# A change to a kernel

A Trainium2 kernel in raw Bass. Each change is traced through the code before it is run; then its result is given, and at the end why.

## The inputs

The reference program's inputs, by name, type and shape:

~~~text
x: float32 [8, 128, 512]
ctx_4096: float32 [8, 128, 512]
mask_Bx1x4096_ff1: float32 [8, 1, 512]
L0_xattn_Wq: float32 [64, 128]
L0_xattn_bq: float32 [64]
L0_xattn_Wk: float32 [64, 128]
L0_xattn_bk: float32 [64]
L0_xattn_Wv: float32 [64, 128]
L0_xattn_bv: float32 [64]
L0_xattn_Wo: float32 [128, 64]
L0_xattn_bo: float32 [128]
L0_ffn_gate_w: float32 [16, 512]
L0_ffn_bias: float32 [16]
L0_ffn_Wg: float32 [16, 256, 512]
L0_ffn_Wu: float32 [16, 256, 512]
L0_ffn_Wd: float32 [16, 512, 256]
L0_ffn_Sg: float32 [256, 512]
L0_ffn_Su: float32 [256, 512]
L0_ffn_Sd: float32 [512, 256]
L1_xattn_Wq: float32 [512, 512]
L1_xattn_bq: float32 [512]
L1_xattn_Wk: float32 [512, 512]
L1_xattn_bk: float32 [512]
L1_ffn_W: float32 [512, 512]
L1_ffn_bias: float32 [512]
L1_ffn_calib_min: float32 [512]
L1_ffn_calib_max: float32 [512]
L2_xattn_Wq: float32 [512, 512]
L2_xattn_Wk: float32 [512, 128]
L2_xattn_Wv: float32 [512, 128]
L2_xattn_Wo: float32 [512, 512]
L2_ffn_A: float32 [8, 16, 512]
L2_ffn_B: float32 [8, 512, 16]
L2_ffn_Wr: float32 [8, 512]
L2_ffn_br: float32 [8]
L3_ffn_gate_w: float32 [512, 8]
L3_ffn_up_w: float32 [512, 1024]
L3_ffn_down_w: float32 [1024, 512]
L3_ffn_fc1_w: float32 [512, 256]
L3_ffn_fc2_w: float32 [256, 512]
L3_ffn_expert_w: float32 [256, 256]
L3_ffn_ln_gamma: float32 [512]
L3_ffn_ln_beta: float32 [512]
~~~

## The kernel

This version passes the check below. Parts that the changes do not touch are left out, as marked.

~~~python
import concourse.bass as bass
from concourse import mybir
from contextlib import ExitStack
F32 = mybir.dt.float32
F32R = mybir.dt.float32r
BF16 = mybir.dt.bfloat16
ALU = mybir.AluOpType
ACT = mybir.ActivationFunctionType
AX = mybir.AxisListType
P = 128
B = 8
D = 512
NC = D // P
T = B * P
# ... lines 15 to 18 left out
RAW = 2048
LN_EPS = 1e-5
class Core:
    def __init__(self, nc, ctx, dram):
        self.nc, self.ctx, self.dram, self.sems = nc, ctx, dram, []
# ... lines 24 to 29 left out
        self.rs = [ctx.enter_context(nc.sbuf_tensor(f"rstd_{i}", [P, B], F32)) for i in range(2)]
        self.next = 0
        self.raw = ctx.enter_context(nc.sbuf_tensor("raw", [P, 2, RAW], F32))
        self.upcoming = []
        self.psum = ctx.enter_context(nc.psum_tensor("banks", [P, 8, BANK], F32))
    def sem(self, name):
        self.sems.append(self.nc.alloc_semaphore(name=name))
        return self.sems[-1]
    def prefetch(self, sp, name, sources=None):
        sources = self.upcoming if sources is None else sources
        if sources:
            prefetched = self.sem(f"{name}_prefetched")
            for i, src in enumerate(sources):
                sp.dma_start(self.raw[:, i, 0:src.shape[1]], src).then_inc(prefetched, 16)
            sp.wait_ge(prefetched, 16 * len(sources))
# ... lines 45 to 55 left out
def sbuf(nc, scope, name, shape, dt=F32):
    return scope.enter_context(nc.sbuf_tensor(name, shape, dt))
class Norm:
    def __init__(self, core, scope, name, stat=None, mv=None, rs=None):
        self.core = core
# ... lines 61 to 86 left out
    def dve(self, dve, b):
        self.stats(dve, b, self.core.x[:, b, :])
# ... lines 89 to 95 left out
def load_inputs_in(core, lay):
    nc = core.nc
    ahead = Ahead(core, lay, "in")
# ... lines 99 to 129 left out
class NormTurned:
    def __init__(self, core, scope, name, hi, lo, bank=0, rows=2):
        self.core, self.hi, self.lo, self.first_bank, self.rows = core, hi, lo, bank, rows
        self.xn = sbuf(core.nc, scope, f"{name}_turn_xn", [P, rows, D])
        self.xn_ready = core.sem(f"{name}_xn_ready")
        self.turned = core.sem(f"{name}_turned")
# ... lines 136 to 141 left out
    def act(self, act, batches=range(B)):
        for b in batches:
            act.wait_ge(self.turned, b + 1)
            act.copy(self.tile(self.hi, b), self.bank(b)).then_inc(self.hi_ready, 1)
# ... lines 146 to 154 left out
    def dve(self, dve, batches=range(B)):
        for b in batches:
            if b >= self.rows:
                dve.wait_ge(self.turned, b - self.rows + 1)
            dve.tensor_scalar(self.xn[:, b % self.rows, :], self.core.x[:, b, :], self.core.mean(b),
                              self.core.rstd(b), ALU.subtract, ALU.mult)\
               .then_inc(self.xn_ready, 1)
            if b >= 1:
                self.rest(dve, b - 1)
            if b == B - 1:
                self.rest(dve, b)
# ... lines 166 to 169 left out
class Weights:
    def __init__(self, core, name, pieces):
        self.core, self.name, self.pieces, self.raw = core, name, pieces, core.raw
# ... lines 173 to 175 left out
    def load(self, sp):
        for i, (src, _, _) in enumerate(self.pieces):
            if i >= 2:
                sp.wait_ge(self.lo_ready, i - 1)
                sp.dma_start(self.raw[:, i % 2, 0:src.shape[1]], src).then_inc(self.loaded[i % 2], 16)
    def prefetch(self, sp, sources=None):
        sp.wait_ge(self.lo_ready, len(self.pieces))
        self.core.prefetch(sp, self.name, sources)
# ... lines 184 to 225 left out
def l0_attention(core):
    nc, dram, ps = core.nc, core.dram, core.psum
    scale = float(A0_DH) ** -0.5
    with ExitStack() as lay:
# ... lines 230 to 239 left out
        with ExitStack() as part:
# ... lines 241 to 243 left out
            xn = sbuf(nc, part, "a0_xn", [P, 2, D])
# ... lines 245 to 254 left out
            ahead = Ahead(core, part, "a0")
# ... lines 256 to 292 left out
            def key_mask(eng, b, ready, before):
                eng.tensor_scalar(mask_of(b), mask_of(b), 0.0, cols[:, C_MASKC:C_MASKC + 1], ALU.is_gt,
                                  ALU.mult).then_inc(ready, 1)
# ... lines 296 to 304 left out
            with nc.Block() as block:
# ... lines 306 to 346 left out
                def _(act):
# ... lines 348 to 361 left out
                    def take_out(u):
# ... lines 363 to 365 left out
                        act.copy(osb[:, u % 2, :], ps[:, V_BANK, :]).then_inc(o_ready, 1)
# ... lines 367 to 387 left out
                def _(dve):
                    def normalise(b):
                        if b >= 2:
                            dve.wait_ge(proj_done, A0_GROUPS * (b - 1))
                        dve.tensor_scalar(xn[:, b % 2, :], core.x[:, b, :], core.mean(b),
                                          core.rstd(b), ALU.subtract, ALU.mult).then_inc(xn_ready, 1)
                    def stack(u):
# ... lines 395 to 402 left out
                        dve.scalar_tensor_tensor(out=kf[:, u % 2, :], in0=ps[:, K_BANK, :],
                                                 scalar=cols[:, C_BK + g:C_BK + g + 1],
                                                 in1=mask_of(b), op0=ALU.add,
                                                 op1=ALU.mult).then_inc(kf_ready, 1)
# ... lines 407 to 425 left out
                    def divide(u):
# ... lines 427 to 430 left out
                        dve.tensor_tensor(
# ... lines 432 to 435 left out
                            ALU.mult).then_inc(on_ready, 1)
                    def maximum(s):
                        dve.wait_ge(scores_done, s + 1)
                        dve.tensor_reduce(
# ... lines 440 to 442 left out
                            AX.X, ALU.max, negate=True).then_inc(max_ready, 1)
                    def lower(s):
# ... lines 445 to 473 left out
                    for b in range(B):
                        dve.wait_ge(out_done, b + 1)
                        dve.scalar_tensor_tensor(out=tmp[:, b % 2, :], in0=ps[:, OUT_BANK + b % 2, :],
                                                 scalar=cols[:, C_BO:C_BO + 1], in1=out_mask[:, b, :],
                                                 op0=ALU.add, op1=ALU.mult).then_inc(tmp_ready, 1)
# ... lines 479 to 598 left out
F0_E, F0_TOPK, F0_I = 16, 4, 256
F0_ALL = F0_E + 1
F0_IC = F0_I // P
F0_HALF = T // 2
F0_GU = NC * 2 * F0_I
F0_JOBS = 2 * F0_IC
FIRST = 0
# ... lines 606 to 612 stand in the diff
        hi = sbuf(nc, lay, "f0_xn_hi", [P, NC, T], F32R)
        lo = sbuf(nc, lay, "f0_xn_lo", [P, NC, T], F32R)
        turned = NormTurned(core, lay, "f0", hi, lo, bank=4, rows=B)
        ahead = Ahead(core, lay, "f0")
        gate = sbuf(nc, lay, "f0_gate", [P, NC, F0_E])
        gate_hi = sbuf(nc, lay, "f0_gate_hi", [P, NC, F0_E], F32R)
# ... lines 619 to 628 stand in the diff
        top = sbuf(nc, lay, "f0_top", [P, B, 8])
        top_at = sbuf(nc, lay, "f0_top_at", [P, B, 8], mybir.dt.uint32)
        pick = sbuf(nc, lay, "f0_pick", [P, B, F0_TOPK, F0_E])
        chosen = sbuf(nc, lay, "f0_chosen", [P, B + 1, F0_E], BF16)
        weight = sbuf(nc, lay, "f0_weight", [P, B, F0_TOPK])
        total = sbuf(nc, lay, "f0_total", [P, B])
        more = sbuf(nc, lay, "f0_more", [P, F0_E, B])
        tiles = sbuf(nc, lay, "f0_tiles", [P, F0_E])
# ... lines 637 to 641 left out
        slot = sbuf(nc, lay, "f0_slot", [P, F0_PICKS])
        slot_u = sbuf(nc, lay, "f0_slot_u", [P, F0_PICKS], mybir.dt.uint32)
        slot_tile = sbuf(nc, lay, "f0_slot_tile", [P, F0_PICKS], mybir.dt.uint32)
        slot_row = sbuf(nc, lay, "f0_slot_row", [P, F0_PICKS], mybir.dt.uint32)
        past = sbuf(nc, lay, "f0_past", [P, F0_TILES, F0_E])
        owner_f = sbuf(nc, lay, "f0_owner_f", [P, F0_TILES])
        owner = sbuf(nc, lay, "f0_owner", [P, F0_TILES], mybir.dt.uint32)
# ... lines 649 to 655 stand in the diff
        gu_lo = sbuf(nc, lay, "f0_gu_lo", [P, NC, 2, F0_I], F32R)
        dn_hi = sbuf(nc, lay, "f0_dn_hi", [P, F0_IC, D], F32R)
        dn_lo = sbuf(nc, lay, "f0_dn_lo", [P, F0_IC, D], F32R)
        sil = sbuf(nc, lay, "f0_sil", [P, 2, F0_HALF])
        z = sbuf(nc, lay, "f0_z", [P, 2, F0_HALF])
        z_hi = sbuf(nc, lay, "f0_z_hi", [P, F0_IC, T], F32R)
        z_lo = sbuf(nc, lay, "f0_z_lo", [P, F0_IC, T], F32R)
        def flat(w):
# ... lines 664 to 677 stand in the diff
        before_ready = core.sem("f0_before_ready")
        logits_done = core.sem("f0_logits_done")
# ... lines 680 to 683 left out
        owner_ready, sent_ready = core.sem("f0_owner_ready"), core.sem("f0_sent_ready")
        tokens_done, token_ready = core.sem("f0_tokens_done"), core.sem("f0_token_ready")
        gu_hi_ready, gu_lo_ready = core.sem("f0_gu_hi_ready"), core.sem("f0_gu_lo_ready")
        dn_hi_ready, dn_lo_ready = core.sem("f0_dn_hi_ready"), core.sem("f0_dn_lo_ready")
        gu_done = core.sem("f0_gu_done")
# ... lines 689 to 706 stand in the diff
            return w[:, :, :].rearrange("p c n -> p (c n)")
        def job_place(j):
            half, ic = divmod(j, F0_IC)
            return ic, slice(half * F0_HALF, (half + 1) * F0_HALF)
        with nc.Block() as block:
            @block.sync
            def _(sp):
                sp.dma_start(gate[:, :, :], dram["f0_gate"]).then_inc(loaded, 16)
                sp.dma_start(bias[:, :], dram["f0_bias"]).then_inc(loaded, 16)
                sp.dma_start(const[:, :], dram["f0_const"]).then_inc(loaded, 16)
                sp.dma_start(before_f[:, :], dram["f0_before"]).then_inc(loaded, 16)
                for b in range(B):
# ... lines 719 to 750 stand in the diff
                    ic, cols = job_place(j)
                    act.wait_ge(gu_done, j + 1)
# ... lines 753 to 756 left out
                    if j == 0:
                        act.copy(flat_dn(dn_hi), dn).then_inc(dn_hi_ready, 1)
                    act.wait_ge(z_ready, j + 1)
                    act.copy(z_hi[:, ic, cols], z[:, j % 2, :]).then_inc(z_hi_ready, 1)
                def tile_x(t):
                    act.wait_ge(t_turned, t + 1)
                    if t >= 2:
                        act.wait_ge(t_gu_done, t - 1)
# ... lines 765 to 774 stand in the diff
                    if t >= 2:
# ... lines 776 to 781 stand in the diff
                act.copy(gate_hi[:, :, :], gate[:, :, :]).then_inc(gate_hi_ready, 1)
                turned.act(act, range(2, B))
                for h in range(HALVES):
                    act.wait_ge(logits_done, h + 1)
                    act.copy(logit[:, h * HT:(h + 1) * HT], ps[0:F0_E, LOGITS - h, :]).then_inc(logit_ready, 1)
# ... lines 787 to 790 left out
                for j in range(1, F0_JOBS):
                    job(j)
# ... lines 793 to 806 stand in the diff
                pool.tensor_copy(before[:, :], before_f[:, :]).then_inc(before_ready, 1)
                pool.wait_ge(gu_hi_ready, 1)
                pool.tensor_tensor(flat(gu_lo), gu, flat(gu_hi).bitcast(F32), ALU.subtract).then_inc(gu_lo_ready, 1)
                for j in range(F0_JOBS):
# ... lines 811 to 813 left out
                                       ALU.subtract).then_inc(z_lo_ready, 1)
                    if j == 0:
# ... lines 816 to 837 stand in the diff
                def gated(j):
                    dve.wait_ge(sil_ready, j + 1)
                    if j >= 2:
                        dve.wait_ge(z_lo_ready, j - 1)
                    dve.tensor_tensor(z[:, j % 2, :], sil[:, j % 2, :], ps[:, 2 * (j % 2) + 1, :],
                                      ALU.mult).then_inc(z_ready, 1)
                def add(b):
                    dve.wait_ge(y_done, b + 1)
                    dve.tensor_tensor(core.x[:, b, :], ps[:, Y_BANK + b % Y_BANKS, :], core.x[:, b, :],
                                      ALU.add).then_inc(y_added, 1)
                steps = 0
                def after(instruction):
                    nonlocal steps
                    steps += 1
                    instruction.then_inc(step, 1)
                    dve.wait_ge(step, steps)
                def choose():
# ... lines 855 to 857 left out
                    for b in range(B):
                        ins = dve.max(top[:, b, :], score[:, b, :])
                    after(ins)
                    for b in range(B):
                        ins = dve.max_index(top_at[:, b, :], top[:, b, :], score[:, b, :])
# ... lines 863 to 867 left out
                    with nc.allow_low_precision("a sum of zeros and at most one 1"):
                        dve.tensor_reduce(chosen[:, 0:B, :], pick[:, :, :, :].rearrange("p b k e -> p b e k"),
                                          AX.X, ALU.add).then_inc(chosen_ready, 1)
# ... lines 871 to 876 left out
                def put():
# ... lines 878 to 890 left out
                    dve.tensor_tensor(past[:, :, :], tile_no.unsqueeze(2).broadcast_to([P, F0_TILES, F0_E]),
                                      ends[:, :].unsqueeze(1).broadcast_to([P, F0_TILES, F0_E]), ALU.is_ge)
                    after(dve.tensor_tensor(picked[:, :, :, :], pick[:, :, :, :],
                                            place[:, :, :].unsqueeze(2).broadcast_to([P, B, F0_TOPK, F0_E]),
                                            ALU.mult))
                    dve.tensor_reduce(owner_f[:, :], past[:, :, :], AX.X, ALU.add)
                    after(dve.tensor_reduce(slot[:, :], picked[:, :, :, :].rearrange("p b k e -> p (b k) e"),
# ... lines 898 to 903 stand in the diff
                def send(b):
                    n = slice(b * F0_TOPK, (b + 1) * F0_TOPK)
                    dve.tensor_tensor(at_row[:, n, :], slot_row[:, n].unsqueeze(2).broadcast_to([P, F0_TOPK, P]),
                                      slot_no.unsqueeze(1).broadcast_to([P, F0_TOPK, P]), ALU.is_equal)
                    after(dve.tensor_tensor(
# ... lines 909 to 925 stand in the diff
                    dve.tensor_tensor(t_x_lo[:, t % 2, :, :],
                                      ps[:, X_BANK + t % 2, :].rearrange("p (c s) -> p c s", c=NC),
                                      t_x_hi[:, t % 2, :, :].bitcast(F32), ALU.subtract).then_inc(t_x_lo_ready, 1)
                def tile_z(t):
# ... lines 930 to 932 left out
                    dve.tensor_tensor(t_z[:, t % 2, :], t_sil[:, t % 2, :], ps[:, GU_BANK + t % 2, F0_I:],
                                      ALU.mult).then_inc(t_z_ready, 1)
                def tile_zt(t):
                    dve.wait_ge(t_z_turned, t + 1)
                    if t >= 2:
                        dve.wait_ge(t_y_done, t - 1)
# ... lines 939 to 949 stand in the diff
                                  ALU.subtract).then_inc(gate_lo_ready, 1)
                turned.dve(dve, range(HB, B))
# ... lines 952 to 961 left out
                    add(b)
                tokens()
# ... lines 964 to 992 stand in the diff
                    ic, cols = job_place(j)
                    if j >= 2:
# ... lines 995 to 1002 left out
                def down():
                    pe.wait_ge(dn_lo_ready, 1)
                    for b in range(B):
                        if b % HB == 0:
                            pe.wait_ge(z_lo_ready, F0_IC * (b // HB + 1))
                        if b >= Y_BANKS:
                            pe.wait_ge(y_added, b - Y_BANKS + 1)
# ... lines 1010 to 1039 left out
                def tokens():
                    for n in range(F0_PICKS):
                        if n % F0_TOPK == 0:
                            pe.wait_ge(sent_ready, n // F0_TOPK + 1)
# ... lines 1044 to 1047 left out
                def tile_turn(t):
                    pe.wait_ge(t_rows_loaded[t % F0_BUFS], 16 * (t // F0_BUFS + 1))
# ... lines 1050 to 1055 left out
                def tile_gu(t):
                    pe.wait_ge(t_gu_lo_ready, t + 1)
# ... lines 1058 to 1065 left out
                    mm.then_inc(t_gu_done, 1)
# ... lines 1067 to 1074 left out
                def tile_down(t):
                    pe.wait_ge(t_dn_loaded[t % F0_BUFS], 16 * (t // F0_BUFS + 1))
                    pe.wait_ge(t_zt_ready, t + 1)
                    if t >= 2:
                        pe.wait_ge(t_y_ready, t - 1)
# ... lines 1080 to 1082 left out
                    mm.then_inc(t_y_done, 1)
# ... lines 1084 to 1094 left out
                pe.wait_ge(y_added, B)
# ... lines 1096 to 1106 left out
def l1_attention(core):
    nc, dram, ps = core.nc, core.dram, core.psum
    scale = float(D) ** -0.5
    with ExitStack() as lay:
        hi = sbuf(nc, lay, "a1_xn_hi", [P, NC, T], F32R)
        lo = sbuf(nc, lay, "a1_xn_lo", [P, NC, T], F32R)
        turned = NormTurned(core, lay, "a1", hi, lo)
# ... lines 1114 to 1137 left out
        ahead = Ahead(core, lay, "a1")
# ... lines 1139 to 1149 left out
        with nc.Block() as block:
# ... lines 1151 to 1160 left out
            def _(act):
# ... lines 1162 to 1177 left out
                def attn_hi(half):
# ... lines 1179 to 1181 left out
                    act.copy(at_hi[:, :], ps[:, T_BANK, :]).then_inc(at_hi_ready, 1)
# ... lines 1183 to 1272 left out
            def _(dve):
# ... lines 1274 to 1280 left out
                def maxima(half):
                    cols = slice(half * HB, (half + 1) * HB)
                    dve.wait_ge(scores_done, half + 1)
                    dve.tensor_reduce(negmax[:, cols], ps[:, S_BANK, :].rearrange("p (b k) -> p b k", b=HB),
                                      AX.X, ALU.max, negate=True).then_inc(negmax_ready, 1)
# ... lines 1286 to 1295 left out
                def add(half):
                    dve.wait_ge(inv_ready, half + 1)
                    for i in range(HB):
                        b = half * HB + i
                        dve.wait_ge(y_done, b + 1)
                        dve.scalar_tensor_tensor(out=core.x[:, b, :], in0=ps[:, 6 + b % 2, :],
                                                 scalar=inv[:, b:b + 1], in1=core.x[:, b, :],
                                                 op0=ALU.mult, op1=ALU.add).then_inc(x_ready, 1)
# ... lines 1304 to 1324 left out
ROUND = 1.5 * 2.0 ** 23
def l1_ffn(core):
    nc, dram, ps = core.nc, core.dram, core.psum
    with ExitStack() as lay:
# ... lines 1329 to 1338 left out
        xn = sbuf(nc, lay, "f1_xn", [P, B, D])
# ... lines 1340 to 1351 left out
        ahead = Ahead(core, lay, "f1")
# ... lines 1353 to 1364 left out
        with nc.Block() as block:
# ... lines 1366 to 1448 left out
            def _(dve):
                steps = 0
                def after(instruction):
                    nonlocal steps
                    steps += 1
                    instruction.then_inc(step, 1)
                    dve.wait_ge(step, steps)
                dve.tensor_scalar(negmean[:, :], core.means(), -1.0, None, ALU.mult).then_inc(negmean_ready, 1)
                def weights():
# ... lines 1458 to 1460 left out
                    for m in range(NC):
                        ins = dve.tensor_scalar(wide[:, m, :], wide[:, m, :], rs[:, m:m + 1], None, ALU.mult)
                    ins.then_inc(wide_ready, 1)
                    after(dve.reciprocal(rs_inv[:, :], rs[:, :]))
                    for m in range(NC):
                        ins = dve.tensor_scalar(wr[:, m, :], w[:, m, :], rs_inv[:, m:m + 1], ROUND,
# ... lines 1467 to 1470 left out
                def clip(half):
                    for b in range(half * HB, (half + 1) * HB):
# ... lines 1473 to 1477 left out
                        ins = dve.tensor_reduce(mxm[:, b:b + 1], xn[:, b, :], AX.X, ALU.max)
# ... lines 1479 to 1548 left out
def l2_project(core, q_st, k_st, v):
    nc, dram, ps = core.nc, core.dram, core.psum
    with ExitStack() as part:
        hi = sbuf(nc, part, "a2_xn_hi", [P, NC, T], F32R)
        lo = sbuf(nc, part, "a2_xn_lo", [P, NC, T], F32R)
        turned = NormTurned(core, part, "a2", hi, lo)
# ... lines 1555 to 1586 left out
        def stack_tile(n, i):
            kind, half, m = jobs[n]
            rows = slice(half * HT, (half + 1) * HT)
            return k_st[:, i, rows] if kind == "k" else q_st[:, m * A2_REP + i, rows]
        with nc.Block() as block:
# ... lines 1592 to 1606 left out
            def _(act):
# ... lines 1608 to 1612 left out
                def stacks(n):
                    for i in (0, 2):
                        act.wait_ge(stack_done, 4 * n + i + 1)
                        if jobs[n][0] == "k":
                            ins = act.activation(stack_tile(n, i), ps[:, 4 + i, :], ACT.Identity,
                                                 bias=ones_row[:, 0:1], scale=1.0)
                        else:
                            ins = act.copy(stack_tile(n, i), ps[:, 4 + i, :])
# ... lines 1621 to 1640 left out
            def _(dve):
# ... lines 1642 to 1646 left out
                def stacks(n):
                    for i in (1, 3):
                        dve.wait_ge(stack_done, 4 * n + i + 1)
                        if jobs[n][0] == "k":
                            ins = dve.tensor_scalar(stack_tile(n, i), ps[:, 4 + i, :], ones_row[:, 0:1],
                                                    None, ALU.add)
                        else:
                            ins = dve.tensor_copy(stack_tile(n, i), ps[:, 4 + i, :])
# ... lines 1655 to 1674 left out
            def _(pe):
                def project(n):
                    kind, half, m = jobs[n]
# ... lines 1678 to 1688 left out
                def stacks(n):
                    kind = jobs[n][0]
# ... lines 1691 to 1722 left out
def l2_attend(core, q_st, k_st, v):
    nc, dram, ps = core.nc, core.dram, core.psum
    scale = float(A2_DH) ** -0.5
    with ExitStack() as part:
# ... lines 1727 to 1729 left out
        on = sbuf(nc, part, "a2_on", [P, 2, A2_KV, A2_REP, A2_DH])
# ... lines 1731 to 1739 left out
        ahead = Ahead(core, part, "a2")
# ... lines 1741 to 1757 left out
        with nc.Block() as block:
# ... lines 1759 to 1792 left out
            def _(dve):
# ... lines 1794 to 1815 left out
                def maximum(s):
                    dve.wait_ge(scores_done, s + 1)
                    tiles = slice(A2_REP * (s % 2), A2_REP * (s % 2 + 1))
# ... lines 1819 to 1822 left out
                def lower(s):
                    b, pair = batch_pair(s)
                    dve.wait_ge(max_turned, s + 1)
                    tiles = q_st[:, pair * A2_REP:(pair + 1) * A2_REP, rows_of(b)]
# ... lines 1827 to 1935 left out
def l2_ffn(core):
    nc, dram, ps = core.nc, core.dram, core.psum
    with ExitStack() as lay:
        hi = sbuf(nc, lay, "f2_xn_hi", [P, NC, T], F32R)
        lo = sbuf(nc, lay, "f2_xn_lo", [P, NC, T], F32R)
        turned = NormTurned(core, lay, "f2", hi, lo)
# ... lines 1942 to 1948 left out
        weight = sbuf(nc, lay, "f2_weight", [P, B, F2_H])
# ... lines 1950 to 1957 left out
        ahead = Ahead(core, lay, "f2")
# ... lines 1959 to 1967 left out
        LOW_BANK, G_BANK, T_BANK, Y_BANK = 2, 4, 6, 0
# ... lines 1969 to 1972 left out
        with nc.Block() as block:
# ... lines 1974 to 2006 left out
            def _(pe):
# ... lines 2008 to 2015 left out
                def lower(h):
# ... lines 2017 to 2047 left out
                def after(instruction):
                    nonlocal steps
                    steps += 1
                    instruction.then_inc(step, 1)
                    dve.wait_ge(step, steps)
# ... lines 2053 to 2087 left out
def l3_attention(core):
    nc, dram, ps = core.nc, core.dram, core.psum
    scale = float(P) ** -0.5
    with ExitStack() as lay:
# ... lines 2092 to 2101 left out
        xn = sbuf(nc, lay, "a3_xn", [P, 2, D])
# ... lines 2103 to 2111 left out
        ahead = Ahead(core, lay, "a3")
# ... lines 2113 to 2125 left out
        with nc.Block() as block:
# ... lines 2127 to 2177 left out
            def _(dve):
                def query(b):
                    if b >= 2:
                        dve.wait_ge(q_lo_ready, b - 1)
                    dve.tensor_scalar(xn[:, b % 2, :], core.x[:, b, :], core.mean(b), core.rstd(b),
                                      ALU.subtract, ALU.mult).then_inc(xn_ready, 1)
# ... lines 2184 to 2273 left out
def l3_ffn(core):
    nc, dram, ps = core.nc, core.dram, core.psum
    with ExitStack() as lay:
        hi = sbuf(nc, lay, "f3_xn_hi", [P, NC, T], F32R)
        lo = sbuf(nc, lay, "f3_xn_lo", [P, NC, T], F32R)
        turned = NormTurned(core, lay, "f3", hi, lo)
# ... lines 2280 to 2282 left out
        up, down = pair("up", [P, F3_INT // UP_N, NC * UP_N]), pair("down", [P, F3_IC, D])
# ... lines 2284 to 2306 left out
        order = [("fc1", 0), ("fc1", 1), ("up", 0), ("expert", 0), ("expert", 1)]
# ... lines 2308 to 2324 left out
        JOB_BANK, G_BANK, SIDE_BANK, MAIN_BANK = 2, 4, 5, 6
# ... lines 2326 to 2328 left out
        with nc.Block() as block:
# ... lines 2330 to 2360 left out
            def _(act):
                def evacuate(n):
                    half, kind, m = jobs[n]
                    act.wait_ge(job_done, n + 1)
                    if kind in SPLIT:
                        if half:
                            act.wait_ge(side_done, HB)
                        act.copy(split_out(kind)[0][:, m, :], ps[:, JOB_BANK + n % 2, :]).then_inc(hi_ready, 1)
                    else:
# ... lines 2370 to 2377 left out
                        act.copy(h[0][:, m, :], relu[:, i % 2, :]).then_inc(h_hi_ready, 1)
# ... lines 2379 to 2407 left out
            def _(dve):
                def evacuate(n):
                    half, kind, m = jobs[n]
# ... lines 2411 to 2420 left out
                def add_side(b):
# ... lines 2422 to 2430 left out
                    dve.tensor_scalar(both[:, b % 2, :], both[:, b % 2, :], norm.mean(b), norm.rstd(b),
                                      ALU.subtract, ALU.mult).then_inc(unit_ready, 1)
# ... lines 2433 to 2436 left out
                def routing():
                    dve.wait_ge(logits_turned, 1)
                    for b in range(B):
                        ins = dve.max(top[:, b, :], ps[:, G_BANK, b * F3_E:(b + 1) * F3_E])
                    ins.then_inc(top_ready, 1)
# ... lines 2442 to 2459 left out
            def _(pe):
                def product(n):
                    half, kind, m = jobs[n]
# ... lines 2463 to 2534 left out
def more_layouts(a, out, np):
# ... lines 2536 to 2541 left out
    gu = np.stack([wg, wu], 1).reshape(F0_ALL, 2, F0_I, NC, P)
    out["f0_gu"] = gu.transpose(0, 4, 3, 1, 2).reshape(F0_ALL, P, F0_GU)
    out["f0_dn"] = wd.transpose(0, 2, 1).reshape(F0_ALL, F0_IC, P, D).transpose(0, 2, 1, 3)\
        .reshape(F0_ALL, P, F0_IC * D)
    out["f0_gate"] = a["L0_ffn_gate_w"].T.reshape(NC, P, F0_E).transpose(1, 0, 2)
    out["f0_bias"] = np.broadcast_to(a["L0_ffn_bias"], (P, F0_E))
    tri = np.zeros((F0_E, F0_E), f32)
# ... lines 2549 to 2555 stand in the diff
    out["ctx_rows"] = halves.transpose(0, 2, 1, 3).reshape(HALVES, P, HB * D)
    out["a1_wk"], out["a1_wq"] = rows(a["L1_xattn_Wk"].T), rows(a["L1_xattn_Wq"].T)
    out["a1_bias"] = np.stack([a["L1_xattn_bk"].reshape(NC, P).T, a["L1_xattn_bq"].reshape(NC, P).T], 1)
    out["f1_w"] = a["L1_ffn_W"].reshape(NC, P, D).transpose(1, 0, 2).reshape(P, NC * D)
    out["f1_cols"] = np.broadcast_to(np.concatenate(
        [a[f"L1_ffn_{key}"] for key in ("calib_min", "calib_max", "bias")]), (P, 3 * D))
    sel_k = np.zeros((A2_KV, A2_DH, 2, A2_PAIRS, 2, A2_SLOT), f32)
# ... lines 2563 to 2582 left out
    up = out["f3_up"].reshape(P, NC, F3_IC // 2, 2 * P)
# ... lines 2584 to 2598 left out
        core = Core(nc, ctx, dram)
        loads = first_loads(dram)
        core.upcoming = loads[LAYERS[0]]
# ... lines 2602 to 2607 left out
def laid_out(inputs):
# ... lines 2609 to 2639 left out
    more_layouts(a, out, np)
    return {k: np.ascontiguousarray(v) for k, v in out.items()}
def kernel(**inputs):
    import concourse.bacc as bacc
    from concourse.bass_utils import run_bass_kernel_spmd
    nc = bacc.Bacc("TRN2", target_bir_lowering=False, num_devices=1)
    arrays = {f"in_{k}": v for k, v in laid_out(inputs).items()}
# ... lines 2647 to 2653 stand in the diff
~~~

## The check

Each version is built for the chip and then run in the instruction-level simulator with its race detector on. The run must end, and the outputs must be finite and agree with the reference within bounds. A version can fail by a data race, a semaphore race, a deadlock, NaN or inf, wrong values, a read of memory that it has not written, or a refusal by the build. The simulator fills memory that was never written with NaN and refuses most reads of bytes that still belong to an earlier tile.

## Change 1, to the kernel above

~~~diff
--- before.py
+++ after.py
@@ -606,7 +606,6 @@
 F0_PICKS = B * F0_TOPK
 F0_TILES = (T * F0_TOPK + F0_E * (P - 1)) // P
 F0_BUFS = 3
-F0_GATHERS = 8
 def l0_ffn(core):
     nc, dram, ps = core.nc, core.dram, core.psum
     with ExitStack() as lay:
@@ -619,10 +618,11 @@
         gate_lo = sbuf(nc, lay, "f0_gate_lo", [P, NC, F0_E], F32R)
         bias = sbuf(nc, lay, "f0_bias", [P, F0_E])
         logit = sbuf(nc, lay, "f0_logit", [F0_E, T])
-        n_const = P + F0_TILES + F0_E + B + F0_E * F0_E + 1
+        n_const = P + F0_TILES + F0_E + B + F0_E * F0_E + 1 + F0_TILES
         const = sbuf(nc, lay, "f0_const", [P, n_const])
-        at = [0, P, P + F0_TILES, P + F0_TILES + F0_E, P + F0_TILES + F0_E + B, n_const - 1, n_const]
-        slot_no, tile_no, expert_no, tokens_no, lower, row_no = (const[:, i:j] for i, j in zip(at, at[1:]))
+        at = [0, P, P + F0_TILES, P + F0_TILES + F0_E, P + F0_TILES + F0_E + B,
+              n_const - F0_TILES - 1, n_const - F0_TILES, n_const]
+        slot_no, tile_no, expert_no, tokens_no, lower, row_no, spare = (const[:, i:j] for i, j in zip(at, at[1:]))
         before_f = sbuf(nc, lay, "f0_before_f", [P, 2 * P])
         before = sbuf(nc, lay, "f0_before", [P, 2 * P], BF16)
         score = sbuf(nc, lay, "f0_score", [P, B, F0_E])
@@ -649,7 +649,17 @@
         at_row = sbuf(nc, lay, "f0_at_row", [P, F0_PICKS, P], BF16)
         at_tile = sbuf(nc, lay, "f0_at_tile", [P, F0_PICKS, F0_TILES], BF16)
         sent = sbuf(nc, lay, "f0_sent", [P, F0_PICKS, 2, F0_TILES], BF16)
+        some = sbuf(nc, lay, "f0_some", [P, F0_E])
+        past_some = sbuf(nc, lay, "f0_past_some", [P, F0_TILES, F0_E])
+        rank = sbuf(nc, lay, "f0_rank", [P, F0_TILES])
+        third = sbuf(nc, lay, "f0_third", [P, F0_TILES], mybir.dt.uint32)
+        buffer = sbuf(nc, lay, "f0_buffer", [P, F0_TILES], mybir.dt.uint32)
+        opens = sbuf(nc, lay, "f0_opens", [P, F0_TILES], mybir.dt.uint32)
         token_row = sbuf(nc, lay, "f0_token_row", [P, F0_TILES])
+        target_f = sbuf(nc, lay, "f0_target_f", [P, F0_TILES])
+        unused = sbuf(nc, lay, "f0_unused", [P, F0_TILES])
+        target = sbuf(nc, lay, "f0_target", [P, F0_TILES], mybir.dt.uint32)
+        token_base = sbuf(nc, lay, "f0_token_base", [P, F0_TILES], mybir.dt.uint32)
         token = sbuf(nc, lay, "f0_token", [P, F0_TILES], mybir.dt.uint32)
         gu, dn = core.raw[:, 0, :], core.raw[:, 1, 0:F0_IC * D]
         gu_hi = sbuf(nc, lay, "f0_gu_hi", [P, NC, 2, F0_I], F32R)
@@ -664,14 +674,13 @@
             return w[:, :, :, :].rearrange("p c g i -> p (c g i)")
         t_gu = sbuf(nc, lay, "f0_t_gu", [P, F0_BUFS, NC, 2 * F0_I])
         t_dn = sbuf(nc, lay, "f0_t_dn", [P, F0_BUFS, F0_IC, D])
-        t_rows = sbuf(nc, lay, "f0_t_rows", [P, F0_BUFS, D])
+        t_y, t_rows = turned.xn[:, 0:F0_BUFS, :], turned.xn[:, F0_BUFS:2 * F0_BUFS, :]
+        picks = [t_gu[:, i, :, :] for i in range(F0_BUFS)] + [turned.xn[:, i:i + F0_TOPK, :] for i in (0, F0_TOPK)]
         t_gu_hi = [flat(gu_hi), hi[:, 0:2, :].rearrange("p c t -> p (c t)")]
         t_gu_lo = [flat(gu_lo), lo[:, 0:2, :].rearrange("p c t -> p (c t)")]
         t_x_hi, t_x_lo = (part[:, 2, :].rearrange("p (i c s) -> p i c s", i=2, c=NC) for part in (hi, lo))
-        t_y = core.raw[:, 1, 0:F0_BUFS * D].rearrange("p (i n) -> p i n", i=F0_BUFS)
         t_sil, t_z = sil[:, :, 0:F0_I], z[:, :, 0:F0_I]
         t_zt = z[:, :, F0_I:].rearrange("p i (c s) -> p i c s", c=F0_IC)
-        gathered = turned.xn
         loaded = core.sem("f0_gate_loaded")
         rows_stored = core.sem("f0_rows_stored")
         gate_hi_ready, gate_lo_ready = core.sem("f0_gate_hi_ready"), core.sem("f0_gate_lo_ready")
@@ -689,18 +698,18 @@
         sil_ready, z_ready = core.sem("f0_sil_ready"), core.sem("f0_z_ready")
         z_hi_ready, z_lo_ready = core.sem("f0_z_hi_ready"), core.sem("f0_z_lo_ready")
         y_done, y_added = core.sem("f0_y_done"), core.sem("f0_y_added")
+        t_stored = [core.sem(f"f0_t_stored_{i}") for i in range(F0_BUFS)]
+        picks_loaded = [core.sem(f"f0_picks_loaded_{b}") for b in range(B)]
+        picks_added = core.sem("f0_picks_added")
         t_gu_loaded = [core.sem(f"f0_t_gu_loaded_{i}") for i in range(F0_BUFS)]
         t_dn_loaded = [core.sem(f"f0_t_dn_loaded_{i}") for i in range(F0_BUFS)]
         t_rows_loaded = [core.sem(f"f0_t_rows_loaded_{i}") for i in range(F0_BUFS)]
-        t_stored = [core.sem(f"f0_t_stored_{i}") for i in range(F0_BUFS)]
         t_turned = core.sem("f0_t_turned")
         t_x_hi_ready, t_x_lo_ready = core.sem("f0_t_x_hi_ready"), core.sem("f0_t_x_lo_ready")
         t_gu_hi_ready, t_gu_lo_ready = core.sem("f0_t_gu_hi_ready"), core.sem("f0_t_gu_lo_ready")
         t_gu_done, t_sil_ready, t_z_ready = (core.sem(f"f0_t_{n}") for n in ("gu_done", "sil_ready", "z_ready"))
         t_z_turned, t_zt_ready = core.sem("f0_t_z_turned"), core.sem("f0_t_zt_ready")
         t_y_done, t_y_ready = core.sem("f0_t_y_done"), core.sem("f0_t_y_ready")
-        g_loaded = [core.sem(f"f0_g_loaded_{i}") for i in range(F0_GATHERS)]
-        g_added = core.sem("f0_g_added")
         Y_BANK, Y_BANKS, PLACE_BANK, LOGITS = 4, 2, 6, 7
         X_BANK, GU_BANK, ZT_BANK, TY_BANK = 0, 2, 4, 6
         def flat_dn(w):
@@ -719,32 +728,40 @@
                     sp.wait_ge(turned.xn_ready, b + 1)
                     sp.dma_start(dram["f0_xn_rows"][b * P:(b + 1) * P, :], turned.xn[:, b, :])\
                       .then_inc(rows_stored, 16)
-                def load(t):
-                    i = t % F0_BUFS
+                sp.dma_start(dram["f0_xn_rows"][T:T + P, :], turned.xn[:, 0, :]).then_inc(rows_stored, 16)
+                def load_gu(t):
+                    e = sp.value_load(owner[0:1, t:t + 1], min_val=1, max_val=F0_E)
+                    i = sp.value_load(buffer[0:1, t:t + 1], min_val=0, max_val=F0_BUFS - 1)
+                    new = sp.value_load(opens[0:1, t:t + 1], min_val=0, max_val=1)
+                    if t >= F0_BUFS:
+                        sp.wait_ge(t_gu_lo_ready, t - F0_BUFS + 1)
+                    sp.dma_start(t_gu[:, bass.ds(i, 1), :, :].rearrange("p i c n -> p (i c n)"),
+                                 dram["f0_gu"][bass.ds(e, 1)].rearrange("e p n -> p (e n)"), cond=new)\
+                      .then_inc(t_gu_loaded[t % F0_BUFS], 16)
+                def load_dn(t):
                     e = sp.value_load(owner[0:1, t:t + 1], min_val=1, max_val=F0_E)
                     if t >= F0_BUFS:
-                        sp.wait_ge(t_gu_lo_ready, t - F0_BUFS + 1)
-                    sp.dma_start(t_gu[:, i, :, :].rearrange("p c n -> p (c n)"),
-                                 dram["f0_gu"][bass.ds(e, 1)].rearrange("e p n -> p (e n)"))\
-                      .then_inc(t_gu_loaded[i], 16)
-                    if t >= F0_BUFS:
                         sp.wait_ge(t_y_done, t - F0_BUFS + 1)
-                    sp.dma_start(t_dn[:, i, :, :].rearrange("p c n -> p (c n)"),
+                    sp.dma_start(t_dn[:, t % F0_BUFS, :, :].rearrange("p c n -> p (c n)"),
                                  dram["f0_dn"][bass.ds(e, 1)].rearrange("e p n -> p (e n)"))\
-                      .then_inc(t_dn_loaded[i], 16)
-                sp.wait_ge(owner_ready, 1)
+                      .then_inc(t_dn_loaded[t % F0_BUFS], 16)
+                sp.wait_ge(owner_ready, 3)
                 for t in range(F0_BUFS):
-                    load(t)
-                for t in range(F0_TILES):
-                    if t + F0_BUFS < F0_TILES:
-                        load(t + F0_BUFS)
-                    sp.wait_ge(t_y_ready, t + 1)
-                    sp.dma_start(dram["f0_y_rows"][t * P:(t + 1) * P, :], t_y[:, t % F0_BUFS, :])\
-                      .then_inc(t_stored[t % F0_BUFS], 16)
-                sp.wait_ge(t_gu_done, F0_TILES)
+                    load_gu(t)
+                    load_dn(t)
+                for t in range(F0_BUFS, F0_TILES):
+                    load_gu(t)
+                    if t > F0_BUFS:
+                        load_dn(t - 1)
+                load_dn(F0_TILES - 1)
+                core.prefetch(sp, "f0")
                 for i in range(F0_BUFS):
                     sp.wait_ge(t_stored[i], 16 * len(range(i, F0_TILES, F0_BUFS)))
-                core.prefetch(sp, "f0")
+                for b in range(B):
+                    if b >= len(picks):
+                        sp.wait_ge(picks_added, F0_TOPK * (b - len(picks) + 1))
+                    sp.dma_start(picks[b % len(picks)], dram["f0_picks"][b].rearrange("k p n -> p k n"))\
+                      .then_inc(picks_loaded[b], 16)
             @block.scalar
             def _(act):
                 def job(j):
@@ -765,10 +782,11 @@
                     act.copy(t_x_hi[:, t % 2, :, :], ps[:, X_BANK + t % 2, :].rearrange("p (c s) -> p c s", c=NC))\
                        .then_inc(t_x_hi_ready, 1)
                 def tile_gu_hi(t):
+                    i = act.value_load(buffer[0:1, t:t + 1], min_val=0, max_val=F0_BUFS - 1)
                     act.wait_ge(t_gu_loaded[t % F0_BUFS], 16 * (t // F0_BUFS + 1))
                     if t >= 2:
                         act.wait_ge(t_gu_done, t - 1)
-                    act.copy(t_gu_hi[t % 2], t_gu[:, t % F0_BUFS, :, :].rearrange("p c n -> p (c n)"))\
+                    act.copy(t_gu_hi[t % 2], t_gu[:, bass.ds(i, 1), :, :].rearrange("p i c n -> p (i c n)"))\
                        .then_inc(t_gu_hi_ready, 1)
                 def tile_silu(t):
                     act.wait_ge(t_gu_done, t + 1)
@@ -776,6 +794,11 @@
                         act.wait_ge(t_z_ready, t - 1)
                     act.activation(t_sil[:, t % 2, :], ps[:, GU_BANK + t % 2, 0:F0_I], ACT.Silu)\
                        .then_inc(t_sil_ready, 1)
+                def tile_y(t):
+                    act.wait_ge(t_y_done, t + 1)
+                    if t >= F0_BUFS:
+                        act.wait_ge(t_stored[t % F0_BUFS], 16 * (t // F0_BUFS))
+                    act.copy(t_y[:, t % F0_BUFS, :], ps[:, TY_BANK + t % 2, :]).then_inc(t_y_ready, 1)
                 turned.act(act, range(0, 2))
                 act.copy(flat(gu_hi), gu).then_inc(gu_hi_ready, 1)
                 act.wait_ge(loaded, 64)
@@ -793,14 +816,19 @@
                 act.wait_ge(gu_lo_ready, 1)
                 act.wait_ge(z_lo_ready, F0_JOBS)
                 act.wait_ge(gu_done, F0_JOBS)
+                act.wait_ge(owner_ready, 3)
                 tile_gu_hi(0)
+                tile_gu_hi(1)
                 tile_x(0)
                 for t in range(F0_TILES):
-                    if t + 1 < F0_TILES:
-                        tile_gu_hi(t + 1)
                     tile_silu(t)
                     if t + 1 < F0_TILES:
                         tile_x(t + 1)
+                    if t + 2 < F0_TILES:
+                        tile_gu_hi(t + 2)
+                    if t >= 1:
+                        tile_y(t - 1)
+                tile_y(F0_TILES - 1)
             @block.gpsimd
             def _(pool):
                 pool.wait_ge(loaded, 64)
@@ -816,22 +844,28 @@
                         pool.wait_ge(dn_hi_ready, 1)
                         pool.tensor_tensor(flat_dn(dn_lo), dn, flat_dn(dn_hi).bitcast(F32),
                                            ALU.subtract).then_inc(dn_lo_ready, 1)
-                pool.wait_ge(rows_stored, 16 * B)
+                pool.wait_ge(rows_stored, 16 * (B + 1))
                 pool.wait_ge(token_ready, 1)
-                for t in range(F0_TILES):
+                def gather(t):
                     if t >= F0_BUFS:
                         pool.wait_ge(t_turned, t - F0_BUFS + 1)
                     pool.indirect_dma_start(t_rows[:, t % F0_BUFS, :], None, dram["f0_xn_rows"],
                                             bass.IndirectOffsetOnAxis(ap=token[:, t:t + 1], axis=0))\
                         .then_inc(t_rows_loaded[t % F0_BUFS], 16)
-                for i in range(F0_BUFS):
-                    pool.wait_ge(t_stored[i], 16 * len(range(i, F0_TILES, F0_BUFS)))
-                for n in range(F0_PICKS):
-                    if n >= F0_GATHERS:
-                        pool.wait_ge(g_added, n - F0_GATHERS + 1)
-                    pool.indirect_dma_start(gathered[:, n % F0_GATHERS, :], None, dram["f0_y_rows"],
-                                            bass.IndirectOffsetOnAxis(ap=slot_u[:, n:n + 1], axis=0))\
-                        .then_inc(g_loaded[n % F0_GATHERS], 16)
+                def scatter(t):
+                    pool.wait_ge(t_y_ready, t + 1)
+                    pool.indirect_dma_start(dram["f0_picks_flat"],
+                                            bass.IndirectOffsetOnAxis(ap=target[:, t:t + 1], axis=0),
+                                            t_y[:, t % F0_BUFS, :], None).then_inc(t_stored[t % F0_BUFS], 16)
+                for t in range(F0_BUFS):
+                    gather(t)
+                for t in range(F0_TILES):
+                    if t + F0_BUFS < F0_TILES:
+                        gather(t + F0_BUFS)
+                    if t >= 2:
+                        scatter(t - 2)
+                scatter(F0_TILES - 2)
+                scatter(F0_TILES - 1)
                 ahead.pool(pool)
             @block.vector
             def _(dve):
@@ -898,6 +932,17 @@
                                             AX.X, ALU.add))
                     dve.tensor_scalar(owner[:, :], owner_f[:, :], 1.0, float(F0_E), ALU.add, ALU.min)\
                        .then_inc(owner_ready, 1)
+                    after(dve.tensor_scalar(some[:, :], tiles[:, :], 0.0, None, ALU.is_gt))
+                    after(dve.tensor_tensor(past_some[:, :, :], past[:, :, :],
+                                            some[:, :].unsqueeze(1).broadcast_to([P, F0_TILES, F0_E]), ALU.mult))
+                    after(dve.tensor_reduce(rank[:, :], past_some[:, :, :], AX.X, ALU.add))
+                    after(dve.tensor_scalar(third[:, :], rank[:, :], 11.0, None, ALU.mult))
+                    after(dve.tensor_scalar(third[:, :], third[:, :], 5, None, ALU.logical_shift_right))
+                    dve.scalar_tensor_tensor(out=buffer[:, :], in0=third[:, :], scalar=-float(F0_BUFS),
+                                             in1=rank[:, :], op0=ALU.mult, op1=ALU.add)
+                    dve.memset(opens[:, 0:1], 1).then_inc(owner_ready, 1)
+                    dve.tensor_tensor(opens[:, 1:], rank[:, 1:], rank[:, 0:F0_TILES - 1], ALU.not_equal)\
+                       .then_inc(owner_ready, 1)
                     after(dve.tensor_copy(slot_u[:, :], slot[:, :]))
                     dve.tensor_scalar(slot_tile[:, :], slot_u[:, :], 7, None, ALU.logical_shift_right)
                     after(dve.tensor_scalar(slot_row[:, :], slot_u[:, :], P - 1, None, ALU.bitwise_and))
@@ -909,17 +954,27 @@
                         at_tile[:, n, :], slot_tile[:, n].unsqueeze(2).broadcast_to([P, F0_TOPK, F0_TILES]),
                         tile_no.unsqueeze(1).broadcast_to([P, F0_TOPK, F0_TILES]), ALU.is_equal))
                     dve.tensor_scalar(sent[:, n, 0, :], at_tile[:, n, :], row_no, None, ALU.mult)
-                    dve.tensor_scalar(sent[:, n, 1, :], at_tile[:, n, :], float(b), None, ALU.mult)\
-                       .then_inc(sent_ready, 1)
+                    for k in range(F0_TOPK):
+                        ins = dve.tensor_scalar(sent[:, b * F0_TOPK + k, 1, :], at_tile[:, b * F0_TOPK + k, :],
+                                                float(b * F0_TOPK + k - F0_PICKS), None, ALU.mult)
+                    ins.then_inc(sent_ready, 1)
                 def tokens():
                     dve.wait_ge(tokens_done, 1)
                     after(dve.tensor_copy(token_row[:, :], ps[:, PLACE_BANK, 0:F0_TILES]))
-                    dve.scalar_tensor_tensor(out=token[:, :], in0=ps[:, PLACE_BANK, F0_TILES:2 * F0_TILES],
-                                             scalar=float(P), in1=token_row[:, :], op0=ALU.mult, op1=ALU.add)\
-                       .then_inc(token_ready, 1)
+                    after(dve.scalar_tensor_tensor(out=target_f[:, :], in0=ps[:, PLACE_BANK, F0_TILES:2 * F0_TILES],
+                                                   scalar=float(P), in1=token_row[:, :], op0=ALU.mult, op1=ALU.add))
+                    after(dve.scalar_tensor_tensor(out=unused[:, :], in0=target_f[:, :], scalar=0.0, in1=spare,
+                                                   op0=ALU.is_ge, op1=ALU.mult))
+                    after(dve.scalar_tensor_tensor(out=target[:, :], in0=target_f[:, :], scalar=float(T * F0_TOPK),
+                                                   in1=unused[:, :], op0=ALU.add, op1=ALU.add))
+                    after(dve.tensor_scalar(token_base[:, :], target[:, :], 9, 7, ALU.logical_shift_right,
+                                            ALU.logical_shift_left))
+                    dve.scalar_tensor_tensor(out=token[:, :], in0=target[:, :], scalar=P - 1, in1=token_base[:, :],
+                                             op0=ALU.bitwise_and, op1=ALU.bitwise_or).then_inc(token_ready, 1)
                 def tile_gu_lo(t):
+                    i = dve.value_load(buffer[0:1, t:t + 1], min_val=0, max_val=F0_BUFS - 1)
                     dve.wait_ge(t_gu_hi_ready, t + 1)
-                    dve.tensor_tensor(t_gu_lo[t % 2], t_gu[:, t % F0_BUFS, :, :].rearrange("p c n -> p (c n)"),
+                    dve.tensor_tensor(t_gu_lo[t % 2], t_gu[:, bass.ds(i, 1), :, :].rearrange("p i c n -> p (i c n)"),
                                       t_gu_hi[t % 2].bitcast(F32), ALU.subtract).then_inc(t_gu_lo_ready, 1)
                 def tile_x_lo(t):
                     dve.wait_ge(t_x_hi_ready, t + 1)
@@ -939,11 +994,6 @@
                     dve.tensor_copy(t_zt[:, t % 2, :, :],
                                     ps[:, ZT_BANK + t % 2, 0:F0_I].rearrange("p (c s) -> p c s", c=F0_IC))\
                        .then_inc(t_zt_ready, 1)
-                def tile_y(t):
-                    dve.wait_ge(t_y_done, t + 1)
-                    if t >= F0_BUFS:
-                        dve.wait_ge(t_stored[t % F0_BUFS], 16 * (t // F0_BUFS))
-                    dve.tensor_copy(t_y[:, t % F0_BUFS, :], ps[:, TY_BANK + t % 2, :]).then_inc(t_y_ready, 1)
                 turned.dve(dve, range(0, HB))
                 dve.wait_ge(gate_hi_ready, 1)
                 dve.tensor_tensor(gate_lo[:, :, :], gate[:, :, :], gate_hi[:, :, :].bitcast(F32),
@@ -964,29 +1014,25 @@
                 dve.wait_ge(z_lo_ready, F0_JOBS)
                 dve.wait_ge(dn_lo_ready, 1)
                 tile_gu_lo(0)
+                tile_gu_lo(1)
                 tile_x_lo(0)
                 for t in range(F0_TILES):
-                    if t + 1 < F0_TILES:
-                        tile_gu_lo(t + 1)
                     tile_z(t)
                     if t + 1 < F0_TILES:
                         tile_x_lo(t + 1)
-                    if t >= 1:
-                        tile_y(t - 1)
                     tile_zt(t)
-                tile_y(F0_TILES - 1)
-                dve.wait_ge(y_added, B)
-                for n in range(F0_PICKS):
-                    b, k = divmod(n, F0_TOPK)
-                    dve.wait_ge(g_loaded[n % F0_GATHERS], 16 * (n // F0_GATHERS + 1))
-                    if k:
-                        dve.wait_ge(g_added, n)
-                    dve.scalar_tensor_tensor(out=core.x[:, b, :], in0=gathered[:, n % F0_GATHERS, :],
-                                             scalar=weight[:, b, k:k + 1], in1=core.x[:, b, :],
-                                             op0=ALU.mult, op1=ALU.add).then_inc(g_added, 1)
-                    if k == F0_TOPK - 1:
-                        dve.wait_ge(g_added, n + 1)
-                        ahead.dve(dve, b)
+                    if t + 2 < F0_TILES:
+                        tile_gu_lo(t + 2)
+                for b in range(B):
+                    dve.wait_ge(picks_loaded[b], 16)
+                    for k in range(F0_TOPK):
+                        if k:
+                            dve.wait_ge(picks_added, F0_TOPK * b + k)
+                        dve.scalar_tensor_tensor(out=core.x[:, b, :], in0=picks[b % len(picks)][:, k, :],
+                                                 scalar=weight[:, b, k:k + 1], in1=core.x[:, b, :],
+                                                 op0=ALU.mult, op1=ALU.add).then_inc(picks_added, 1)
+                    dve.wait_ge(picks_added, F0_TOPK * (b + 1))
+                    ahead.dve(dve, b)
             @block.tensor
             def _(pe):
                 def job(j):
@@ -2549,7 +2595,8 @@
     tri[np.tril_indices(F0_E, -1)] = 1.0
     out["f0_const"] = np.concatenate([np.broadcast_to(row, (P, row.size)) for row in (
         np.arange(P, dtype=f32), np.arange(F0_TILES, dtype=f32), np.arange(F0_E, dtype=f32),
-        P * np.arange(B, dtype=f32), tri.reshape(-1))] + [np.arange(P, dtype=f32)[:, None]], 1)
+        P * np.arange(B, dtype=f32), tri.reshape(-1))] + [np.arange(P, dtype=f32)[:, None],
+        np.arange(P, dtype=f32)[:, None] + P * (np.arange(F0_TILES, dtype=f32) % 4)], 1)
     out["f0_before"] = np.concatenate([np.triu(np.ones((P, P), f32), 1), np.ones((P, P), f32)], 1)
     halves = a["ctx_4096"].reshape(HALVES, HB, P, D)
     out["ctx_turned"] = np.stack([rows(h.reshape(HT, D).T) for h in halves])
@@ -2647,7 +2694,8 @@
     dram = {k[3:]: nc.dram_tensor(k, v.shape, mybir.dt.from_np(v.dtype), kind="ExternalInput").ap()
             for k, v in arrays.items()}
     dram["out"] = nc.dram_tensor("out", (B, P, D), F32, kind="ExternalOutput").ap()
-    dram["f0_xn_rows"] = nc.dram_tensor("f0_xn_rows", (T, D), F32, kind="Internal").ap()
-    dram["f0_y_rows"] = nc.dram_tensor("f0_y_rows", (F0_TILES * P, D), F32, kind="Internal").ap()
+    dram["f0_xn_rows"] = nc.dram_tensor("f0_xn_rows", (T + P, D), F32, kind="Internal").ap()
+    dram["f0_picks_flat"] = nc.dram_tensor("f0_picks", (T * F0_TOPK + 4 * P, D), F32, kind="Internal").ap()
+    dram["f0_picks"] = dram["f0_picks_flat"][0:T * F0_TOPK, :].rearrange("(b k p) n -> b k p n", k=F0_TOPK, p=P)
     build(nc, dram)
     return run_bass_kernel_spmd(nc, [arrays], core_ids=[0]).results[0]["out"]
~~~

### Trace

1. The hunks, in the diff's order.
   - Constants: `F0_GATHERS` goes; `const` gains a 47-column `spare`.
   - SBUF: `some`, `past_some`, `rank`, `third`, `buffer`, `opens`, `target_f`, `unused`, `target` and `token_base` are new.
   - Aliases: `t_y` is now `turned.xn` rows 0-2 and `t_rows` rows 3-5; `picks` is three `t_gu` buffers plus xn 0-3 and 4-7.
   - Semaphores: `g_*` go; `picks_loaded` (8) and `picks_added` come.
   - Sync: a ninth row store; `load_gu` with `cond=new`; separate `load_dn`; prefetch earlier; picks loads.
   - Scalar: dynamic `tile_gu_hi`, new order, `tile_y` moved here.
   - Pool: gathers and scatters interleaved.
   - Vector: rank arithmetic, new `sent`, new `tokens`, dynamic `tile_gu_lo`, `tile_y` and `wait_ge(y_added, B)` gone, final sum from picks.
   - Host and DRAM: `f0_const` wider, `f0_xn_rows` of T+P rows, `f0_picks`.

2. Constants. F0_TILES = (4096 + 16·127)//128 = 47 and F0_PICKS = 32. `at` places `lower` at 199..455 (256 wide), `row_no` at 455 and `spare` at 456..503. The host concatenates 128+47+16+8+256, then 1, then [128,47]. The widths match.

3. Space. New per partition: 64 + 3008 + 8·188 + 188 = 4764 bytes. Removed: `t_rows`, 3·512·4 = 6144. The total falls.

4. Rank. `past_some` counts nonempty experts whose tiles have ended, so `rank` begins at 0 and rises by at most 1 per tile, since a nonempty expert owns at least one tile. `third` = rank·11 >> 5: ranks 2, 3, 5, 6, 15, 16 give 0, 1, 1, 2, 5, 5, which is floor(rank/3). `buffer` is rank mod 3, in 0..2. Each dependent DVE step is held by `after`. Values stay below 2^24, so the fp32 arithmetic is exact.

5. Does `owner_ready >= 3` cover `buffer`, which has no increment? The later memset and `opens[1:]` on the same engine carry the increments. The Trainium skill on VectorE gives a strict FIFO queue, with the next op starting only after the pipe empties, except unheld starts. The final increment therefore follows `buffer` on that account, and `for b in range(B): ins = dve.max(...)` then `after(ins)` uses the same form. DVE's own `value_load` comes after several later `after` waits. `opens[:, 0:1]` is set to 1, so tile 0 does load.

6. Can `load_gu(t)` overwrite a buffer still in use? It waits `t_gu_lo_ready >= t-2`, so tile t-3 is finished. When `new` is 1 with rank r, ranks r-1 and r-2 each used at least one tile, so rank r-3 last ran at tile t-3 or earlier. `t_gu_lo_ready` for that tile also implies that the ACT copy was done.

   A tile whose load is skipped reads weights that ACT waited for at an earlier tile. The counts need the skipped DMA to increment still: 16·(t//3+1) is waited for every tile. The Trainium skill does not say how `cond` treats the semaphore, and no printed line shows a missing increment. One load per semaphore is in flight, because load t follows tile t-3.

7. `sent` and `tokens`. Part 1 now holds n-32, from -32 to -1, and part 0 holds 0..127; bf16 represents all of them exactly. A used slot gives `target_f` = 128(n-32)+p, at most -1; an empty slot gives 0. Then `target` = 128n+p, or 4096 + p + 128(t%4), at most 4607, inside 4096+512 rows.

   `token_base` = (target>>9)<<7 = 128b, since n = 4b+k. `token` = base | (target & 127) = 128b+p; an empty slot gives 1024+p, at most 1151, inside T+P. Those extra rows come from the ninth store, and pool waits 16·9.

   Is the bitwise `scalar_tensor_tensor` legal? Both ops are bitwise, and all three tensors are uint32. The Trainium skill on scalar operands has raw-bit immediates as raw patterns; the integer 127 is given as an int, as in `P - 1` for `slot_row`. It stands, with some doubt over the immediate's encoding.

8. Scatter. `scatter(t)` waits `t_y_ready >= t+1`, and ACT's `tile_y(t)` waits `t_stored[t%3] >= 16·(t//3)`, so tile t-3 has landed. At most t, t-1 and t-2 are in flight; spare rows differ by t%4 and real rows are unique. No two writes in flight name one row. All 4096 pick rows are written, since every pick has one slot.

9. Reuse of `turned.xn`. `t_y` row 0 is first written by `tile_y(0)`; earlier readers are the nine stores and the PE turns. Pool waits `rows_stored` before `gather(0)`, which leads through turn, gate-up and down to `tile_y(0)`. Gathers into rows 3-5 sit behind the same wait and `token_ready`, which follows all logits. `gather(t)` waits for the turn of t-3.

10. Picks loads. SP waits for 16, 16 and 15 scatters (semaphores at 256, 256, 240), hence all 47 tiles. Then `t_gu`, `t_y` and `t_rows` have no reader left. At b=5 it waits `picks_added >= 4`; at b=7, 12, freeing `picks[2]`. The view row (4b+k)·128+p agrees with `target`. DVE waits `picks_loaded[b]`, and chains the sums by `picks_added`.

11. Removed wait `y_added >= B` on DVE. The `add(b)` writes precede `tokens()`, which waits on `step` increments of later DVE instructions, and the tile chain runs through other engines too. The read of `core.x` is ordered.

12. Deadlock. ACT in iteration t: silu(t), x(t+1), gu_hi(t+2) needing `t_gu_done >= t+1`, then y(t-1) needing down(t-1). DVE: z(t), x_lo(t+1), zt(t), gu_lo(t+2). For t=2: gu_hi(4) needs gate-up of tile 2, whose hi and lo were made in iteration 0 and x in iteration 1; y(1) needs zt(1), made in DVE iteration 1.

    SP: load_gu(4) waits gu_lo(1), then load_dn(3) waits down(0). Pool: gather(5) waits turn(2), then scatter(0); y(3) needs scatter(0). At the end scatters 45 and 46 follow y(45), y(46). PE's loop order (lines 1084 to 1094) is left out; either placing of down(t-1) next to gate-up(t) or gate-up(t+1) is served by these orders.

13. PSUM and `raw`. ACT now empties banks 6 and 7; `tile_down` waits `t_y_ready`. DVE's last read of `PLACE_BANK` 6 is before `token_ready`. Prefetch into `core.raw` follows `t_gu_lo_ready` waits, behind DVE's `dn_lo_ready` wait, with `t_y` no longer there.

14. Weighing. No certain fault was found. The riskiest new access is the conditional load into a rank-chosen `t_gu` buffer, closed by `sp.wait_ge(t_gu_lo_ready, t - F0_BUFS + 1)`. Residual doubt lies in `cond` and the bitwise immediate. The forecast is a pass.

Verdict before the run: it passes the check (chance of passing: 76 in 100).

### Result

The version passed the check. It also gave the right result on a Trainium2 chip.

## Why change 1 passed

A near version failed with a data race:

~~~text
RaceCondition: Single-core race (core 0)
WRITE(f0_picks) without proper synchronization with prior op WRITE(f0_picks) that updates f0_t_stored_1 to 128, but this WRITE only waited on f0_t_stored_1 >= 112 since its last clear or decrement (8 increments before that are not counted). Both are SDMA packets (numbered per (queue, engine) ring, over the whole run, in the order their producers registered them): prior is packet #50 on SWDGE queue 0 (qPoolDynamic) engine 3; current is packet #52 on SWDGE queue 0 (qPoolDynamic) engine 3: same ring (engine 3), but no packet from #50 up to (not including) #52 carries DMB or WB, and a bit on the l [cut]
[cut]
~~~

From that version to this one:

~~~diff
--- before.py
+++ after.py
@@ -619,8 +619,9 @@
         bias = sbuf(nc, lay, "f0_bias", [P, F0_E])
         logit = sbuf(nc, lay, "f0_logit", [F0_E, T])
-        n_const = P + F0_TILES + F0_E + B + F0_E * F0_E + 1
+        n_const = P + F0_TILES + F0_E + B + F0_E * F0_E + 1 + F0_TILES
         const = sbuf(nc, lay, "f0_const", [P, n_const])
-        at = [0, P, P + F0_TILES, P + F0_TILES + F0_E, P + F0_TILES + F0_E + B, n_const - 1, n_const]
-        slot_no, tile_no, expert_no, tokens_no, lower, row_no = (const[:, i:j] for i, j in zip(at, at[1:]))
+        at = [0, P, P + F0_TILES, P + F0_TILES + F0_E, P + F0_TILES + F0_E + B,
+              n_const - F0_TILES - 1, n_const - F0_TILES, n_const]
+        slot_no, tile_no, expert_no, tokens_no, lower, row_no, spare = (const[:, i:j] for i, j in zip(at, at[1:]))
         before_f = sbuf(nc, lay, "f0_before_f", [P, 2 * P])
         before = sbuf(nc, lay, "f0_before", [P, 2 * P], BF16)
@@ -963,5 +964,6 @@
                     after(dve.scalar_tensor_tensor(out=target_f[:, :], in0=ps[:, PLACE_BANK, F0_TILES:2 * F0_TILES],
                                                    scalar=float(P), in1=token_row[:, :], op0=ALU.mult, op1=ALU.add))
-                    after(dve.tensor_scalar(unused[:, :], target_f[:, :], 0.0, row_no, ALU.is_ge, ALU.mult))
+                    after(dve.scalar_tensor_tensor(out=unused[:, :], in0=target_f[:, :], scalar=0.0, in1=spare,
+                                                   op0=ALU.is_ge, op1=ALU.mult))
                     after(dve.scalar_tensor_tensor(out=target[:, :], in0=target_f[:, :], scalar=float(T * F0_TOPK),
                                                    in1=unused[:, :], op0=ALU.add, op1=ALU.add))
@@ -2594,5 +2596,6 @@
     out["f0_const"] = np.concatenate([np.broadcast_to(row, (P, row.size)) for row in (
         np.arange(P, dtype=f32), np.arange(F0_TILES, dtype=f32), np.arange(F0_E, dtype=f32),
-        P * np.arange(B, dtype=f32), tri.reshape(-1))] + [np.arange(P, dtype=f32)[:, None]], 1)
+        P * np.arange(B, dtype=f32), tri.reshape(-1))] + [np.arange(P, dtype=f32)[:, None],
+        np.arange(P, dtype=f32)[:, None] + P * (np.arange(F0_TILES, dtype=f32) % 4)], 1)
     out["f0_before"] = np.concatenate([np.triu(np.ones((P, P), f32), 1), np.ones((P, P), f32)], 1)
     halves = a["ctx_4096"].reshape(HALVES, HB, P, D)
@@ -2693,5 +2696,5 @@
     dram["out"] = nc.dram_tensor("out", (B, P, D), F32, kind="ExternalOutput").ap()
     dram["f0_xn_rows"] = nc.dram_tensor("f0_xn_rows", (T + P, D), F32, kind="Internal").ap()
-    dram["f0_picks_flat"] = nc.dram_tensor("f0_picks", (T * F0_TOPK + P, D), F32, kind="Internal").ap()
+    dram["f0_picks_flat"] = nc.dram_tensor("f0_picks", (T * F0_TOPK + 4 * P, D), F32, kind="Internal").ap()
     dram["f0_picks"] = dram["f0_picks_flat"][0:T * F0_TOPK, :].rearrange("(b k p) n -> b k p n", k=F0_TOPK, p=P)
     build(nc, dram)
~~~

The easiest break is two unordered DRAM writes to one spare row of `f0_picks`. Up to three scatters are in flight: pool's `scatter(t)` waits `t_y_ready >= t+1`, and ACT's `tile_y(t)` waits `t_stored[t % F0_BUFS]` only for tile t-3. Real picks have distinct rows; empty slots do not.

In the near version `unused` came from `row_no`, so every empty slot p went to row 4096+p whatever the tile. Its message fits. The prior write raises `f0_t_stored_1` to 128, the eighth scatter there, tile 22. The current one has waited only for 112, so it is likely scatter 23 or 24, since `tile_y(25)` would wait for 128. The cut message names neither tile nor row.

Here `spare` adds `P * (t % 4)`, and `4 * P` spare rows exist. A block recurs after four tiles, and tile t-4 has landed because `tile_y(t-1)` waited for it on ACT's queue before `tile_y(t)`.

The rule comes from the message and the Trainium skill's DMA page: being on one ring does not order two DMAs' writes to the same bytes; the message found no barrier bit between these two packets, and the ordering that a kernel author has for them is the completion semaphore. The printed reads of `f0_picks` stop at row T*F0_TOPK, so harm to the near version's output on a chip looks unlikely; not run.

The trace in hindsight. The forecast was right. Step 8 decided it: at most t, t-1 and t-2 in flight, and spare rows that differ by t%4. Recounted, 4096+p+128(t%4) tops out at 4607, inside 4608 rows. Step 14 ranked the conditional load above this place, though step 8 had closed it.

Step 6 left the semaphore of a skipped `cond` DMA open, and step 7 the bitwise immediate; the simulator pass and the right result on the chip settle both for this kernel. Step 12 rests on the left-out PE loop, and said so. Step 5 leans on queue order for `buffer`, which carries no increment of its own.

To carry over. When a change turns stores into indirect scatters with padding rows, count the scatters in flight from the buffer waits and check that the padding targets repeat only after a scatter whose completion has been waited for, even if nothing reads those rows.
